# A change to a kernel

A Trainium2 kernel in Tile for eight cores. Each change is traced through the code before it is run; then its result is given, and at the end why.

## The inputs

From the reference program:

~~~python
kernel_name = 'mk_adaln_d2_jaxref_r8_0a9a56'
~~~

The reference program's inputs, by name, type and shape, before any split over the cores:

~~~text
L0_attn_x: bfloat16 [4, 512, 128]
L0_attn_Wqkv: bfloat16 [384, 128]
L0_attn_Wout: bfloat16 [128, 128]
L0_attn_bout: bfloat16 [128]
L0_ffn_rms_w: bfloat16 [128]
L0_ffn_gate_w: bfloat16 [8, 128]
L0_ffn_W1: bfloat16 [8, 128, 512]
L0_ffn_b1: bfloat16 [8, 512]
L0_ffn_W2: bfloat16 [8, 512, 128]
L0_ffn_b2: bfloat16 [8, 128]
L0_c: bfloat16 [4, 128]
L0_wmod: bfloat16 [128, 768]
L1_attn_past_states: bfloat16 [2, 1, 256, 128]
L1_attn_Wq: bfloat16 [128, 128]
L1_attn_bq: bfloat16 [128]
L1_attn_Wk: bfloat16 [128, 128]
L1_attn_bk: bfloat16 [128]
L1_attn_Wv: bfloat16 [128, 128]
L1_attn_bv: bfloat16 [128]
L1_attn_Wo: bfloat16 [128, 128]
L1_attn_bo: bfloat16 [128]
L1_attn_Wrq: bfloat16 [128, 128]
L1_attn_brq: bfloat16 [128]
L1_attn_Wrk: bfloat16 [128, 128]
L1_attn_brk: bfloat16 [128]
L1_attn_Wrv: bfloat16 [128, 128]
L1_attn_brv: bfloat16 [128]
L1_attn_Wg: bfloat16 [256, 128]
L1_attn_bg: bfloat16 [128]
L1_ffn_Wg: bfloat16 [128, 8]
L1_ffn_W1: bfloat16 [8, 128, 512]
L1_ffn_W3: bfloat16 [8, 128, 512]
L1_ffn_W2: bfloat16 [8, 512, 128]
L1_c: bfloat16 [4, 128]
L1_wmod: bfloat16 [128, 768]
~~~

## The kernel

This version passes the check below.

~~~python
import contextlib
import numpy as np
import concourse.bass as bass
import concourse.tile as tile
from concourse import mybir
from concourse.libnrt import (
    PhysicalAddress,
    get_dma_mask_from_physical,
    logical_to_physical_core_id,
)
F32 = mybir.dt.float32
BF = mybir.dt.bfloat16
FH = mybir.dt.float16
ALU = mybir.AluOpType
ACTF = mybir.ActivationFunctionType
AX = mybir.AxisListType
SCALE = 8.0 ** -0.5
NEG = -1.0e30
def input_shard_spec():
    b = ("core_a", "core_b")
    return {
        "L0_attn_x": (b, None, None),
        "L0_c": (b, None),
        "L1_c": (b, None),
    }
def _tables():
    cols = {}
    parts = []
    off = 0
    def add(name, a):
        nonlocal off
        a = np.asarray(a, np.float32)
        cols[name] = (off, a.shape[1])
        parts.append(a)
        off += a.shape[1]
    p = np.arange(128)
    r = p % 32
    add("ident", np.eye(128))
    add("sgq", -1.0 * ((r >= 8) & (r < 16))[:, None])
    sk = -1.0 * ((r >= 16) & (r < 24))
    add("sgk", np.stack([sk + (r == 24), sk + (r == 25)], 1))
    add("hm", np.stack([p // 32 == j for j in range(4)], 1))
    add("aug", np.stack([r == 24, r == 25], 1))
    add("e0", np.broadcast_to(p[:, None] == 0, (128, 128)))
    add("iota8", np.broadcast_to(np.arange(8), (128, 8)))
    mk = np.zeros((2, 128, 64), np.float32)
    mq = np.zeros((2, 128, 256), np.float32)
    for c in range(2):
        a = np.arange(64)
        mk[c] = np.where(p[:, None] <= 2 * a[None] + c, 0.0, NEG)
        mq[c] = np.where(np.arange(256)[None] <= 2 * p[:, None] + c, 0.0, NEG)
    common = np.concatenate(parts, 1)
    return common, cols, np.concatenate([mk, mq], 2)
def kernel(tc, ins, outs):
    nc = tc.nc
    out = outs[0]
    V, S, G, T = nc.vector, nc.scalar, nc.gpsimd, nc.tensor
    common, cols, percore = _tables()
    groups = [list(range(8))]
    NCOM = common.shape[1]
    com_d = nc.inline_tensor(common, name="com_tab")
    per_d = nc.inline_tensor(percore, name="per_tab")
    pid = nc.partition_id()
    par = pid % 2
    st = contextlib.ExitStack()
    with st:
        wp = st.enter_context(tc.sbuf_pool(name="w", bufs=1))
        sp = st.enter_context(tc.sbuf_pool(name="s", bufs=2))
        pmx = st.enter_context(tc.psum_pool(name="pmx", bufs=3))
        pex = st.enter_context(tc.psum_pool(name="pex", bufs=2))
        po = st.enter_context(tc.psum_pool(name="po", bufs=1))
        pm = st.enter_context(tc.psum_pool(name="pm", bufs=2))
        def bmx():
            return pmx.tile([128, 512], F32, name="mx")
        def bex():
            return pex.tile([128, 512], F32, name="ex")
        def misc(dt=F32):
            return pm.tile([128, 512 if dt == F32 else 1024], dt, name="misc")
        x0 = ins["L0_attn_x"]
        SY = nc.sync
        def load(name, shape, ap, eng=None, dt=BF):
            t = wp.tile(shape, dt, name=name)
            (eng or SY).dma_start(out=t[:], in_=ap)
            return t
        def col(name, v, eng=None):
            return load(name, [128, 1], v.rearrange("(d o) -> d o", o=1), eng)
        xf = load("xf", [128, 4, 128], x0[0].rearrange("(t p) d -> p t d", p=128))
        com = load("com", [128, NCOM], com_d[:, :], S, F32)
        c0 = load("c0", [128, 1], ins["L0_c"].rearrange("o k -> k o"))
        wqkv = load("wqkv", [128, 3, 128], ins["L0_attn_Wqkv"].rearrange("(s e) d -> e s d", s=3), S)
        wmod0 = load("wmod0", [128, 768], ins["L0_wmod"][:, :])
        per = load("per", [128, 320], per_d[bass.ds(par, 1)].rearrange("o p f -> (o p) f"), G, F32)
        xo = load("xo", [128, 2, 128], x0[0].rearrange("(b a c) d -> a c b d", c=2, b=2)[:, bass.ds(par, 1)].rearrange("a c b d -> a (c b) d"), G)
        wout = load("wout", [128, 128], ins["L0_attn_Wout"][:, :])
        gatew = load("gatew", [8, 128], ins["L0_ffn_gate_w"][:, :])
        bout_bc = load("bout_bc", [128, 128], ins["L0_attn_bout"].rearrange("(o d) -> o d", o=1).to_broadcast([128, 128]))
        rmsw = col("rmsw", ins["L0_ffn_rms_w"])
        past = load("past", [128, 4, 128], ins["L1_attn_past_states"].rearrange("q b (t p) d -> p (q b t) d", p=128))
        wl = {}
        c1 = load("c1", [128, 1], ins["L1_c"].rearrange("o k -> k o"))
        wmod1 = load("wmod1", [128, 768], ins["L1_wmod"][:, :])
        for n in ("Wrk", "Wrv", "Wq", "Wk", "Wv", "Wo", "Wrq"):
            wl[n] = load("l1" + n, [128, 128], ins["L1_attn_" + n][:, :])
        wg2 = load("wg2", [128, 2, 128], ins["L1_attn_Wg"].rearrange("(s d) e -> d s e", s=2))
        bl = {}
        for n in ("bv", "bo", "brv", "bg"):
            bl[n] = col("l1" + n, ins["L1_attn_" + n])
        wgate1 = load("wgate1", [128, 8], ins["L1_ffn_Wg"][:, :])
        b1p = wp.tile([128, 512], BF, name="b1p")
        b2p = wp.tile([128, 1024], BF, name="b2p")
        biasq = wp.tile([128, 2, 512], BF, name="biasq")
        mh = wp.tile([128, 8], F32, name="mh")
        G.memset(mh[:], -0.5)
        mpl_s, mpl_r, mpad = [], [], []
        for blk in range(2):
            a = wp.tile([128, 4, 4, 32], FH, name=f"mpls{blk}")
            V.memset(a[:], 0.0)
            mpl_s.append(a)
            a = wp.tile([128, 4, 4, 32], FH, name=f"mplr{blk}")
            V.memset(a[:], 0.0)
            mpl_r.append(a)
            a = wp.tile([128, 128], FH, name=f"mpad{blk}")
            V.memset(a[:], 0.0)
            mpad.append(a)
        pts = []
        for i in range(8):
            t = wp.tile([128, 512], FH, name=f"pt{i}")
            if i < 4:
                G.memset(t[:].rearrange("p (a k) -> p a k", a=2)[:, :, 0:64], 0.0)
            else:
                G.memset(t[:, 0:64], 0.0)
            pts.append(t)
        pt_n = [0]
        def next_pt(kind):
            pt_n[0] += 1
            return pts[pt_n[0] % 4 + 4 * kind] if kind < 2 else pts[pt_n[0] % 8]
        va0 = wp.tile([128, 4, 16, 17], FH, name="va0")
        var = wp.tile([128, 4, 16, 17], FH, name="var")
        va1 = wp.tile([128, 4, 16, 17], FH, name="va1")
        for a in (va0, var, va1):
            V.memset(a[:, :, :, 16:17], 1.0)
        V.memset(b1p[:], 0.0)
        V.memset(b2p[:], 0.0)
        V.memset(biasq[:], 0.0)
        w1 = load("w1", [128, 8, 512], ins["L0_ffn_W1"].rearrange("e d f -> d e f"))
        w2 = load("w2", [128, 8, 4, 128], ins["L0_ffn_W2"].rearrange("e (f c) d -> f e c d", c=4))
        SY.dma_start(out=b1p[0:8, :], in_=ins["L0_ffn_b1"][:, :])
        SY.dma_start(out=b2p[0:1, :], in_=ins["L0_ffn_b2"].rearrange("(o e) d -> o (e d)", o=1))
        for i, n in enumerate(("bq", "brq")):
            for r in range(3):
                SY.dma_start(out=biasq[0:1, i].rearrange("p (h z) -> p h z", z=32)[:, :, 8 * r:8 * r + 8],
                             in_=ins["L1_attn_" + n].rearrange("(o h e) -> o h e", o=1, e=8))
        f1 = load("f1", [128, 8, 512], ins["L1_ffn_W1"].rearrange("e d f -> d e f"))
        def tab(name):
            o, n = cols[name]
            return com[:, o:o + n]
        hT1 = wp.tile([128, 2, 2, 128], FH, name="hT1")
        hTp = wp.tile([128, 2, 2, 128], FH, name="hTp")
        every = wp.tile([128, 8, 256], BF, name="every")
        V.memset(every[:], 0.0)
        cc = st.enter_context(tc.collective(replica_groups=groups, shared_outs=[hTp[:], every[:]], sems=3))
        sem_x = cc.sems[0:2]
        sem_g = cc.sems[2]
        idf = tab("ident")
        idb = wp.tile([128, 128], BF, name="idb")
        V.tensor_copy(idb[:], idf)
        sgq, sgk, aug, iota8, hm = tab("sgq"), tab("sgk"), tab("aug"), tab("iota8"), tab("hm")
        acopy = lambda o, i: S.activation(o, i, ACTF.Copy)
        idh = wp.tile([128, 128], FH, name="idh")
        acopy(idh[:], idf)
        mkb = wp.tile([128, 64], BF, name="mkb")
        mqb = wp.tile([128, 256], BF, name="mqb")
        e0 = wp.tile([128, 128], BF, name="e0")
        def rstd(ms_ap, n, eps, nm):
            v = sp.tile([128, n], F32, name=f"v{n}{nm}")
            V.tensor_scalar(v[:], ms_ap, eps, None, ALU.add)
            r = sp.tile([128, n], F32, name=f"r{n}{nm}")
            G.tensor_tensor(r[:], v[:], mh[:, 0:n], ALU.pow)
            return r
        def stats(aps, nm):
            n = len(aps)
            bs = sp.tile([128, n, 6], F32, name=f"bs{n}{nm}")
            mv = sp.tile([128, n, 2], F32, name=f"mv{n}{nm}")
            for i, a in enumerate(aps):
                V.bn_stats(bs[:, i], a)
                V.bn_aggr(mv[:, i], bs[:, i])
            return mv
        def lnorm(dst_list, aps, nm):
            mv = stats(aps, nm)
            r = rstd(mv[:, :, 1], len(aps), 1e-5, nm)
            for i, a in enumerate(aps):
                V.tensor_scalar(dst_list[i], a, mv[:, i, 0:1], r[:, i:i + 1], ALU.subtract, ALU.mult)
        zf = wp.tile([128, 4, 128], F32, name="zf")
        lnorm([zf[:, i] for i in range(4)], [xf[:, i] for i in range(4)], "a")
        def mods(ct, wm, nm):
            sg = sp.tile([128, 1], F32, name="sg")
            S.activation(sg[:], ct[:], ACTF.Tanh, scale=0.5)
            sc = sp.tile([128, 1], F32, name="sc")
            hc = sp.tile([128, 1], F32, name="hc")
            V.tensor_scalar(hc[:], ct[:], 0.5, None, ALU.mult)
            V.scalar_tensor_tensor(sc[:], sg[:], 1.0, hc[:], ALU.add, ALU.mult)
            s3 = wp.tile([128, 3], BF, name="s3" + nm)
            rs = sp.tile([128, 1], F32, name="rs_")
            V.tensor_copy(s3[:, 0:1], sc[:])
            V.tensor_tensor(rs[:], sc[:], s3[:, 0:1], ALU.subtract)
            V.tensor_copy(s3[:, 1:2], rs[:])
            V.tensor_tensor(s3[:, 2:3], rs[:], s3[:, 1:2], ALU.subtract)
            ps = misc()
            for s in range(6):
                for k in range(3):
                    T.matmul(ps[:, s:s + 1], wm[:, s * 128:(s + 1) * 128], s3[:, k:k + 1], start=(k == 0), stop=(k == 2))
            mt = wp.tile([128, 6], F32, name="mt" + nm)
            V.tensor_copy(mt[:], ps[:, 0:6])
            V.tensor_scalar(mt[:, 1:2], mt[:, 1:2], 1.0, None, ALU.add)
            V.tensor_scalar(mt[:, 4:5], mt[:, 4:5], 1.0, None, ALU.add)
            mr = wp.tile([128, 4, 128], F32, name="mr" + nm)
            ps = misc()
            for k in range(3):
                T.matmul(ps[:, 0:512], s3[:, k:k + 1].to_broadcast([128, 128]), wm[:, 256:768], start=(k == 0), stop=(k == 2))
            S.activation(mr[:].rearrange("p s d -> p (s d)"), ps[:], ACTF.Copy)
            V.tensor_scalar(mr[:, 2], mr[:, 2], 1.0, None, ALU.add)
            def clampg(g, n):
                a = sp.tile([128, n], F32, name=f"cga{n}")
                b = sp.tile([128, n], F32, name=f"cgb{n}")
                V.tensor_scalar(b[:], g, -0.25, None, ALU.min)
                V.scalar_tensor_tensor(a[:], g, 0.25, b[:], ALU.max, ALU.subtract)
                V.scalar_tensor_tensor(a[:], g, 0.0, a[:], ALU.is_ge, ALU.mult)
                V.tensor_tensor(g, a[:], b[:], ALU.add)
            clampg(mr[:, 0], 128)
            clampg(mr[:, 3], 128)
            clampg(mt[:, 2:3], 1)
            return mt, mr
        mt0, mr0 = mods(c0, wmod0, "0")
        def replicate(name, src, eng):
            t = wp.tile([128, 4, 4, 32], BF, name=name)
            G.memset(t[:, :, :, 24:32], 0.0)
            for r in range(3):
                eng(t[:, :, :, 8 * r:8 * r + 8], src.rearrange("p (g j e) -> p g j e", g=4, j=4))
            return t
        def trps(src, n=128):
            ps = misc(BF)
            T.transpose(ps[:, 0:n], src, idb[0:n, 0:n])
            return ps[:, 0:n]
        wq0 = replicate("wq0", trps(wqkv[:, 0]), acopy)
        wk0 = replicate("wk0", trps(wqkv[:, 1]), acopy)
        wv0 = wp.tile([128, 128], BF, name="wv0")
        acopy(wv0[:], trps(wqkv[:, 2]))
        woutT = wp.tile([128, 128], F32, name="woutT")
        acopy(woutT[:], trps(wout[:]))
        gwT = wp.tile([128, 8], F32, name="gwT")
        acopy(gwT[:], trps(gatew[:], 8))
        gcopy = lambda o, i: G.tensor_copy(o, i)
        gcopy(mqb[:], per[:, 64:320])
        gcopy(mkb[:], per[:, 0:64])
        gcopy(e0[:], tab("e0"))
        b2x = b2p
        G.tensor_scalar(b2x[:], b2p[:], 2.0, None, ALU.mult)
        wrk1 = replicate("wrk1", wl["Wrk"][:], gcopy)
        wk1 = replicate("wk1", wl["Wk"][:], gcopy)
        wq1 = replicate("wq1", wl["Wq"][:], gcopy)
        wrq1 = replicate("wrq1", wl["Wrq"][:], gcopy)
        wo1 = wp.tile([128, 128], F32, name="wo1")
        gcopy(wo1[:], wl["Wo"][:])
        wgt = wp.tile([128, 8], F32, name="wgt")
        gcopy(wgt[:], wgate1[:])
        def ksplit(dst, ps, p):
            n = ps.shape[1]
            t = sp.tile([128, 512], FH, name="kst")
            S.activation(t[:, 0:n], ps, ACTF.Identity, bias=aug[:, p:p + 1])
            V.scalar_tensor_tensor(dst, t[:, 0:n], sgk[:, p:p + 1], ps, ALU.mult, ALU.add)
        def vsplit(va, kb, n, ps):
            v = ps.rearrange("p (k h e) -> p k h e", k=n, h=16)
            for k in range(n):
                S.activation(va[:, kb + k, :, 0:8], v[:, k], ACTF.Copy)
                V.tensor_tensor(va[:, kb + k, :, 8:16], v[:, k], va[:, kb + k, :, 0:8], ALU.subtract)
        def qsplit(ps):
            t = sp.tile([128, 512], FH, name="qst")
            S.activation(t[:], ps, ACTF.Copy)
            q = sp.tile([128, 4, 128], FH, name="qs")
            V.scalar_tensor_tensor(q[:].rearrange("p g q -> p (g q)"), t[:], sgq[:, 0:1], ps, ALU.mult, ALU.add)
            return q
        def attn_max(key, st_, kz, P, causal, blk):
            qs = st_["q"]
            mpl = (mpl_s if P == 1 else mpl_r)[blk]
            cq = sp.tile([128, 4, 128], FH, name="cq")
            st_["cq"] = cq
            small = causal and blk == 0
            for un in range(8 if small else 16):
                b = bmx()
                if small:
                    for i in range(2):
                        h = 2 * un + i
                        T.matmul(b[:, 256 * i:256 * i + 256], idb[:], mqb[:], start=True, stop=False)
                        T.matmul(b[:, 256 * i:256 * i + 256], qs[:, h // 4], kz[:, h, 0:256], start=False, stop=True)
                    h0, n = 2 * un, 2
                else:
                    h0, n = un, 1
                    if causal:
                        T.matmul(b[:, 256:512], idb[:], mqb[:], start=True, stop=False)
                        T.matmul(b[:, 256:512], qs[:, h0 // 4], kz[:, h0, 256:512], start=False, stop=True)
                        T.matmul(b[:, 0:256], qs[:, h0 // 4], kz[:, h0, 0:256], start=True, stop=True)
                    else:
                        T.matmul(b[:], qs[:, h0 // 4], kz[:, h0], start=True, stop=True)
                g, j = h0 // 4, h0 % 4
                if P == 2:
                    V.tensor_reduce(mpl[:, g, j, 24:26], b[:].rearrange("p (q t) -> p q t", q=2), AX.X, ALU.max, negate=True)
                else:
                    V.tensor_reduce(mpl[:, g, j:j + n, 24], b[:].rearrange("p (a t) -> p a t", a=n), AX.X, ALU.max, negate=True)
                if (h0 + n) % 8 == 0:
                    mps = misc()
                    for i, k in enumerate((g - 1, g)):
                        T.matmul(mps[:, i * 128:(i + 1) * 128], mpl[:, k].rearrange("p j z -> p (j z)"), idh[:], start=True, stop=True)
                    V.tensor_tensor(cq[:, g - 1:g + 1], mps[:, 0:256].rearrange("p (g q) -> p g q", q=128), qs[:, g - 1:g + 1], ALU.add)
                yield
        def attn_exp(key, st_, kz, va, P, causal, blk):
            cq = st_["cq"]
            t1 = sp.tile([128, 2, 2, 16, 8], F32, name="t1")[:, 0:P]
            small = causal and blk == 0
            kind = (0 if small else 1) if causal else 2
            for p in range(P):
                ot = po.tile([128, 512], F32, name="o")
                o = ot[:, 0:272].rearrange("p (h e) -> p h e", h=16)
                pend = []
                for un in range(8 if small or P == 2 else 16):
                    if small:
                        pcs = [(256 * i + 128 * s, 2 * un + i, 1 - s, 64 * (1 - s)) for i in range(2) for s in range(2)]
                    elif causal:
                        pcs = [(128 * s, un, 3 - s, 64 * (s == 0)) for s in range(4)]
                    elif P == 2:
                        pcs = [(256 * i + 128 * s, 2 * un + i, 2 * p + s, 0) for i in range(2) for s in range(2)]
                    else:
                        pcs = [(128 * s, un, s, 0) for s in range(4)]
                    b = bex()
                    for c_, h, kb, q0 in pcs:
                        diag = causal and kb >= (0 if small else 2)
                        T.matmul(b[:, c_ + q0:c_ + 128], kz[:, h, kb * 128:(kb + 1) * 128], cq[:, h // 4, q0:128], start=True, stop=not diag)
                        if diag:
                            T.matmul(b[:, c_ + q0:c_ + q0 + 64], idb[:], mkb[:], start=False, stop=True)
                    pt = next_pt(kind)
                    if small:
                        v = lambda t: t[:].rearrange("p (a k) -> p a k", a=2)[:, :, 64:256]
                    elif causal:
                        v = lambda t: t[:, 64:512]
                    else:
                        v = lambda t: t[:]
                    S.activation(v(pt), v(b), ACTF.Exp, scale=SCALE)
                    def pv(pcs=pcs, pt=pt):
                        hs_ = [x[1] for x in pcs]
                        for k, (c_, h, kb, q0) in enumerate(pcs):
                            T.matmul(o[:, h], pt[:, c_:c_ + 128], va[:, kb, h], start=(k == 0 or hs_[k - 1] != h),
                                     stop=(k == len(pcs) - 1 or hs_[k + 1] != h))
                    pend.append(pv)
                    if len(pend) > 2:
                        pend.pop(0)()
                    yield
                for f_ in pend:
                    f_()
                rc = sp.tile([128, 16], F32, name="rc")
                V.reciprocal(rc[:], o[:, :, 16])
                V.tensor_tensor(t1[:, p].rearrange("p l h e -> p h l e"), o[:, :, 0:16].rearrange("p h (l e) -> p h l e", l=2),
                                rc[:].unsqueeze(2).unsqueeze(3).to_broadcast([128, 16, 2, 8]), ALU.mult)
                yield
            ps = misc()
            n = 2 * P
            tv = t1.rearrange("p a l h e -> p (a l) (h e)")
            for k in range(n):
                T.matmul(ps[:, 0:128], tv[:, k], idf, start=(k == 0), stop=(k == n - 1))
            st_["c"] = ps[:, 0:128]
            yield
        tp = misc()
        for i in range(4):
            T.transpose(tp[:, i * 128:(i + 1) * 128], zf[:, i], idf)
        hf = wp.tile([128, 512], F32, name="hf")
        hTs = wp.tile([128, 2, 512], FH, name="hTs")
        V.tensor_scalar(hf[:], tp[:], mt0[:, 1:2], mt0[:, 0:1], ALU.mult, ALU.add)
        acopy(hTs[:, 0], hf[:])
        V.tensor_tensor(hTs[:, 1], hf[:], hTs[:, 0], ALU.subtract)
        hq = wp.tile([128, 2, 2, 128], FH, name="hq")
        for l in range(2):
            V.tensor_copy(hq[:, l], hTs[:, l].rearrange("p (b a c) -> p c b a", c=2, b=2)[:, bass.ds(par, 1)].rearrange("p c b a -> p (c b) a"))
        def keys(ks, kz, w, parts, off, n, aug_half, key, eng):
            for g in range(4):
                b = bex()
                for k, a in enumerate(parts):
                    T.matmul(b[:, 0:n], w[:, g].rearrange("p j z -> p (j z)"), a, start=(k == 0), stop=(k == len(parts) - 1))
                if aug_half:
                    for p in range(2):
                        ksplit(ks[:, g, 256 * p:256 * p + 256], b[:, 256 * p:256 * p + 256], p)
                else:
                    ksplit(ks[:, g, off:off + n], b[:, 0:n], 0)
                yield
                variants(kz, ks, range(4 * g, 4 * g + 4), off, n, eng)
                yield
        def variants(kz, ks, hs, c0_, n, eng):
            for h in hs:
                if eng(h) == "act":
                    S.activation(kz[:, h, c0_:c0_ + n], ks[:, h // 4, c0_:c0_ + n], ACTF.Copy, scale=hm[:, h % 4:h % 4 + 1])
                else:
                    V.tensor_scalar(kz[:, h, c0_:c0_ + n], ks[:, h // 4, c0_:c0_ + n], hm[:, h % 4:h % 4 + 1], None, ALU.mult)
        mixed = lambda h: "act" if h % 4 == 3 else "dve"
        def values(va, kb, w, parts):
            ps = misc()
            for i, pl in enumerate(parts):
                for k, a in enumerate(pl):
                    T.matmul(ps[:, i * 128:(i + 1) * 128], a, w, start=(k == 0), stop=(k == len(pl) - 1))
            vsplit(va, kb, len(parts), ps[:, 0:128 * len(parts)])
        ks0 = wp.tile([128, 4, 512], FH, name="ks0")
        kz0 = wp.tile([128, 16, 512], FH, name="kz0")
        kzr = wp.tile([128, 16, 512], FH, name="kzr")
        kz1 = kz0
        xb = wp.tile([128, 2, 128], F32, name="xb")
        gab = wp.tile([128, 128], F32, name="gab")
        V.tensor_tensor(gab[:], mr0[:, 0], bout_bc[:], ALU.mult)
        for blk in range(2):
            V.tensor_tensor(xb[:, blk], xo[:, blk], gab[:], ALU.add)
        rmsf = wp.tile([128, 1], F32, name="rmsf")
        V.tensor_copy(rmsf[:], rmsw[:])
        ksr = wp.tile([128, 4, 512], FH, name="ksr")
        prep = {}
        def prep_gen():
            prep["m1"] = mods(c1, wmod1, "1")
            yield
            tp = misc(BF)
            for i in range(4):
                T.transpose(tp[:, i * 128:(i + 1) * 128], past[:, i], idb[:])
            pT = wp.tile([128, 512], BF, name="pT")
            acopy(pT[:], tp[:, 0:512])
            yield
            yield from keys(ksr, kzr, wrk1, [pT[:]], 0, 512, True, "KR", lambda h: "dve")
            values(var, 0, wl["Wrv"][:], [[pT[:, kb * 128:(kb + 1) * 128]] for kb in range(4)])
            bf = wp.tile([128, 4], F32, name="bf")
            for i, n in enumerate(("bv", "bo", "brv", "bg")):
                V.tensor_copy(bf[:, i:i + 1], bl[n][:])
            bop = wp.tile([128, 1], F32, name="bop")
            ps = misc()
            T.matmul(ps[:, 0:1], wl["Wo"][:], bl["bv"][:], start=True, stop=True)
            V.tensor_tensor(bop[:], ps[:, 0:1], bf[:, 1:2], ALU.add)
            bgh = wp.tile([128, 1], F32, name="bgh")
            V.tensor_scalar(bgh[:], bf[:, 3:4], 0.5, None, ALU.mult)
            prep["bop"], prep["bgh"], prep["brv"] = bop, bgh, bf[:, 2:3]
            yield
        x1 = wp.tile([128, 2, 128], F32, name="x1")
        x2 = wp.tile([128, 2, 128], F32, name="x2")
        x3 = wp.tile([128, 2, 128], F32, name="x3")
        def bc_mask(m8, pool):
            r = []
            for i in range(2):
                bv = pool()[:].rearrange("p (e q) -> p e q", e=4)
                for e in range(4):
                    T.matmul(bv[:, e], m8[:, 4 * i + e:4 * i + e + 1].to_broadcast([128, 128]), idh[:], start=True, stop=True)
                r.append(bv)
            return r
        def top8(lps):
            lg = sp.tile([128, 8], F32, name="lg")
            V.tensor_copy(lg[:], lps)
            v8 = sp.tile([128, 8], F32, name="v8")
            i8 = sp.tile([128, 8], mybir.dt.uint32, name="i8")
            V.max(v8[:], lg[:])
            V.max_index(i8[:], v8[:], lg[:])
            i8f = sp.tile([128, 8], F32, name="i8f")
            V.tensor_copy(i8f[:], i8[:])
            return lg, v8, i8f
        def exchange(blk):
            for arm in tc.SwitchCoreId([mybir.EngineType.Pool], n=512):
                lg = arm.logical
                peer = lg - lg % 8 + ((lg % 8) ^ 1)
                pd = logical_to_physical_core_id(peer, arm.node_id_4, trn_type="TRN2")
                ps_ = logical_to_physical_core_id(lg, arm.node_id_4, trn_type="TRN2")
                pa = PhysicalAddress.from_phys(pd)
                mask = get_dma_mask_from_physical(ps_, pd)
                cc.remote_dma(hTp[:, blk], hT1[:, blk], remote_sem=sem_x[blk], pid=pa.pnc, routing_id=pa.rid, dma_engine_mask=mask)
        def l0_query(st_, blk):
            ps = misc()
            for g in range(4):
                for l in range(2):
                    T.matmul(ps[:, g * 128:(g + 1) * 128], wq0[:, g].rearrange("p j z -> p (j z)"), hq[:, l, blk], start=(l == 0), stop=(l == 1))
            st_["q"] = qsplit(ps[:])
        def l0_tail(st_, blk):
            ct = sp.tile([128, 128], F32, name="ct")
            acopy(ct[:], st_["c"])
            yield
            ps = misc()
            T.matmul(ps[:, 0:128], ct[:], woutT[:], start=True, stop=True)
            yield
            t = sp.tile([128, 128], F32, name="t0")
            V.tensor_tensor(t[:], ps[:, 0:128], mr0[:, 0], ALU.mult)
            V.tensor_tensor(x1[:, blk], t[:], xb[:, blk], ALU.add)
            z = sp.tile([128, 128], F32, name="z")
            lnorm([z[:]], [x1[:, blk]], "b")
            yield
            V.tensor_tensor(z[:], z[:], mr0[:, 2], ALU.mult)
            V.tensor_tensor(z[:], z[:], mr0[:, 1], ALU.add)
            mv = stats([z[:]], "c")
            ms = sp.tile([128, 1], F32, name="ms")
            V.scalar_tensor_tensor(ms[:], mv[:, 0, 0:1], mv[:, 0, 0:1], mv[:, 0, 1:2], ALU.mult, ALU.add)
            r = rstd(ms[:], 1, 1e-6, "c")
            yield
            zh = sp.tile([128, 128], F32, name="zh")
            V.tensor_scalar(zh[:], z[:], r[:], None, ALU.mult)
            yield
            tp = misc()
            T.transpose(tp[:, 0:128], zh[:], idf)
            xn = sp.tile([128, 128], F32, name="xn")
            S.activation(xn[:], tp[:, 0:128], ACTF.Copy, scale=rmsf[:])
            yield
            xs = sp.tile([128, 2, 128], FH, name="xs")
            V.tensor_copy(xs[:, 0], xn[:])
            V.tensor_tensor(xs[:, 1], xn[:], xs[:, 0], ALU.subtract)
            yield
            ps = misc()
            T.matmul(ps[:, 0:8], xn[:], gwT[:], start=True, stop=True)
            lg, v8, i8f = top8(ps[:, 0:8])
            yield
            nm = sp.tile([128, 1], F32, name="nm")
            V.tensor_scalar(nm[:], v8[:, 0:1], -1.0, None, ALU.mult)
            ex = sp.tile([128, 8], F32, name="ex")
            se = sp.tile([128, 1], F32, name="se")
            S.activation(ex[:], lg[:], ACTF.Exp, bias=nm[:], accum_out=se[:])
            rs = sp.tile([128, 1], F32, name="rs")
            V.reciprocal(rs[:], se[:])
            mp = mpad[blk]
            V.tensor_scalar(mp[:, 0:8], iota8, i8f[:, 0:1], None, ALU.is_equal)
            mw = sp.tile([128, 8], F32, name="mw")
            V.tensor_scalar(mw[:], mp[:, 0:8], rs[:], 0.5, ALU.mult, ALU.mult)
            yield
            mb = bc_mask(mp[:, 0:8], bmx)
            mbs = sp.tile([128, 8, 128], FH, name="mbs")
            for i in range(2):
                acopy(mbs[:, 4 * i:4 * i + 4], mb[i])
            yield
            ps = misc()
            T.matmul(ps[:, 0:128], mp[:], idh[:], start=True, stop=True)
            mT = sp.tile([128, 128], FH, name="mT")
            acopy(mT[:], ps[:, 0:128])
            yield
            xm = sp.tile([128, 2, 8, 128], FH, name="xm")
            for l in range(2):
                V.tensor_tensor(xm[:, l], mbs[:], xs[:, l].unsqueeze(1).to_broadcast([128, 8, 128]), ALU.mult)
            yield
            hp = misc()
            for fc in range(4):
                for e in range(8):
                    for l in range(2):
                        T.matmul(hp[:, fc * 128:(fc + 1) * 128], w1[:, e].rearrange("p (f c) -> p c f", c=4)[:, fc], xm[:, l, e], start=(e == 0 and l == 0), stop=False)
                T.matmul(hp[:, fc * 128:(fc + 1) * 128], b1p[:].rearrange("p (f c) -> p c f", c=4)[:, fc], mT[:], start=False, stop=True)
                yield
            th = sp.tile([128, 512], F32, name="th")
            S.activation(th[:], hp[:], ACTF.Tanh, scale=0.5)
            hsf = sp.tile([128, 512], F32, name="hsf")
            V.scalar_tensor_tensor(hsf[:], th[:], 1.0, hp[:], ALU.add, ALU.mult)
            hs = sp.tile([128, 2, 4, 128], FH, name="hs")
            hsv = hs[:].rearrange("p l c q -> p l (c q)")
            acopy(hsv[:, 0], hsf[:])
            V.tensor_tensor(hsv[:, 1], hsf[:], hsv[:, 0], ALU.subtract)
            yield
            b = [bmx(), bmx()]
            for g in range(2):
                T.matmul(b[g][:], e0[:], b2x[:, 512 * g:512 * g + 512], start=True, stop=False)
                for l in range(2):
                    for fc in range(4):
                        T.matmul(b[g][:].rearrange("p (e d) -> p e d", e=4), hs[:, l, fc], w2[:, 4 * g:4 * g + 4, fc], start=False, stop=(l == 1 and fc == 3))
                    yield
            bv = lambda e: b[e // 4][:, (e % 4) * 128:(e % 4 + 1) * 128]
            acc = [sp.tile([128, 128], F32, name=f"acc{i}") for i in range(2)]
            for k in range(2):
                V.tensor_scalar(acc[k][:], bv(k), mw[:, k:k + 1], None, ALU.mult)
            for e in range(2, 8):
                V.scalar_tensor_tensor(acc[e % 2][:], bv(e), mw[:, e:e + 1], acc[e % 2][:], ALU.mult, ALU.add)
            V.tensor_tensor(acc[1][:], acc[0][:], acc[1][:], ALU.add)
            t = sp.tile([128, 128], F32, name="t0")
            V.tensor_tensor(t[:], acc[1][:], mr0[:, 3], ALU.mult)
            V.tensor_tensor(x2[:, blk], t[:], x1[:, blk], ALU.add)
            yield
            z1 = sp.tile([128, 128], F32, name="z")
            lnorm([z1[:]], [x2[:, blk]], "d")
            yield
            tp = misc()
            T.transpose(tp[:, 0:128], z1[:], idf)
            yield
            h1 = sp.tile([128, 128], F32, name="h1")
            mt1 = prep["m1"][0]
            V.tensor_scalar(h1[:], tp[:, 0:128], mt1[:, 1:2], mt1[:, 0:1], ALU.mult, ALU.add)
            V.tensor_copy(hT1[:, blk, 0], h1[:])
            V.tensor_tensor(hT1[:, blk, 1], h1[:], hT1[:, blk, 0], ALU.subtract)
            exchange(blk)
            yield
        def adv(g, n=1000):
            for _ in range(n):
                try:
                    next(g)
                except StopIteration:
                    return
        def merge(*jobs):
            tot = max(n for _, n in jobs)
            done = [0] * len(jobs)
            for t in range(1, tot + 1):
                for i, (g, n) in enumerate(jobs):
                    while done[i] * tot < n * t:
                        adv(g, 1)
                        done[i] += 1
        A = [{}, {}]
        f3, f2 = w1, w2
        ks1 = ks0
        def key_part(part, src):
            c_ = slice(128 * part, 128 * part + 128)
            b = bex()
            for g in range(4):
                for l in range(2):
                    T.matmul(b[:, g * 128:(g + 1) * 128], wk1[:, g].rearrange("p j z -> p (j z)"), src[:, l], start=(l == 0), stop=(l == 1))
            t = sp.tile([128, 512], FH, name="kst")
            S.activation(t[:], b[:], ACTF.Identity, bias=aug[:, 0:1])
            V.scalar_tensor_tensor(ks1[:, :, c_], t[:].rearrange("p (g k) -> p g k", g=4), sgk[:, 0:1], b[:].rearrange("p (g k) -> p g k", g=4), ALU.mult, ALU.add)
            yield
            kv = kz1[:].rearrange("p (g j) k -> p j g k", j=4)
            for j in range(4):
                if j == 3:
                    S.activation(kv[:, j, :, c_], ks1[:, :, c_], ACTF.Copy, scale=hm[:, j:j + 1])
                else:
                    V.tensor_scalar(kv[:, j, :, c_], ks1[:, :, c_], hm[:, j:j + 1], None, ALU.mult)
            yield
        def val_part(part, src):
            values(va1, part, wl["Wv"][:], [[src[:, l] for l in range(2)]])
        yo = wp.tile([128, 2, 128], BF, name="yo")
        def qproj(w, parts, bi):
            ps = misc()
            for g in range(4):
                for k, a in enumerate(parts):
                    T.matmul(ps[:, g * 128:(g + 1) * 128], w[:, g].rearrange("p j z -> p (j z)"), a, start=(k == 0), stop=False)
                T.matmul(ps[:, g * 128:(g + 1) * 128], biasq[:, bi, g * 128:(g + 1) * 128], e0[:], start=False, stop=True)
            return qsplit(ps[:])
        def l1_mid(st_, blk):
            bop = prep["bop"]
            ct = sp.tile([128, 128], F32, name="ct")
            acopy(ct[:], st_["c"])
            yield
            ps = misc()
            T.matmul(ps[:, 0:128], wo1[:], ct[:], start=True, stop=True)
            yield
            oT = sp.tile([128, 128], F32, name="oT")
            V.tensor_scalar(oT[:], ps[:, 0:128], bop[:], None, ALU.add)
            os_ = sp.tile([128, 2, 128], FH, name="os")
            V.tensor_copy(os_[:, 0], oT[:])
            V.tensor_tensor(os_[:, 1], oT[:], os_[:, 0], ALU.subtract)
            st_["q"] = qproj(wrq1, [os_[:, 0], os_[:, 1]], 1)
            st_["oT"], st_["os"] = oT, os_
            yield
        def l1_mix(st_, blk):
            oT, os_ = st_["oT"], st_["os"]
            mt1, bgh, brv = prep["m1"][0], prep["bgh"], prep["brv"]
            rT = sp.tile([128, 128], F32, name="rT")
            V.tensor_scalar(rT[:], st_["c"], 0.5, brv, ALU.mult, ALU.add)
            rTh = sp.tile([128, 128], FH, name="rTh")
            V.tensor_copy(rTh[:], rT[:])
            yield
            ps = misc()
            for l in range(2):
                T.matmul(ps[:, 0:128], wg2[:, 0], os_[:, l], start=(l == 0), stop=False)
            T.matmul(ps[:, 0:128], wg2[:, 1], rTh[:], start=False, stop=True)
            tg = sp.tile([128, 128], F32, name="tg")
            S.activation(tg[:], ps[:, 0:128], ACTF.Tanh, scale=0.5, bias=bgh[:])
            yield
            df = sp.tile([128, 128], F32, name="df")
            V.tensor_tensor(df[:], rT[:], oT[:], ALU.subtract)
            V.scalar_tensor_tensor(df[:], tg[:], 1.0, df[:], ALU.add, ALU.mult)
            V.scalar_tensor_tensor(df[:], df[:], 0.5, oT[:], ALU.mult, ALU.add)
            mx = sp.tile([128, 128], F32, name="mx")
            V.tensor_scalar(mx[:], df[:], mt1[:, 2:3], None, ALU.mult)
            yield
            tp = misc()
            T.transpose(tp[:, 0:128], mx[:], idf)
            yield
            V.tensor_tensor(x3[:, blk], x2[:, blk], tp[:, 0:128], ALU.add)
            z = sp.tile([128, 128], F32, name="z")
            lnorm([z[:]], [x3[:, blk]], "e")
            yield
            tp = misc()
            T.transpose(tp[:, 0:128], z[:], idf)
            yield
            xf3 = sp.tile([128, 128], F32, name="xn")
            V.tensor_scalar(xf3[:], tp[:, 0:128], mt1[:, 4:5], mt1[:, 3:4], ALU.mult, ALU.add)
            xn = sp.tile([128, 128], FH, name="xn3")
            acopy(xn[:], xf3[:])
            yield
            ps = misc()
            T.matmul(ps[:, 0:8], xf3[:], wgt[:], start=True, stop=True)
            lg, v8, i8f = top8(ps[:, 0:8])
            yield
            dd = sp.tile([128, 1], F32, name="dd")
            V.tensor_tensor(dd[:], v8[:, 0:1], v8[:, 1:2], ALU.subtract)
            th = sp.tile([128, 1], F32, name="th1")
            S.activation(th[:], dd[:], ACTF.Tanh, scale=0.5)
            wa = sp.tile([128, 1], F32, name="wa")
            V.tensor_scalar(wa[:], th[:], 0.5, 0.5, ALU.mult, ALU.add)
            wb = sp.tile([128, 1], F32, name="wb")
            V.tensor_scalar(wb[:], th[:], -0.5, 0.5, ALU.mult, ALU.add)
            ma = sp.tile([128, 8], F32, name="ma")
            V.tensor_scalar(ma[:], iota8, i8f[:, 0:1], wa[:], ALU.is_equal, ALU.mult)
            mb_ = sp.tile([128, 8], F32, name="mb_")
            V.tensor_scalar(mb_[:], iota8, i8f[:, 1:2], wb[:], ALU.is_equal, ALU.mult)
            m8 = sp.tile([128, 8], FH, name="m8")
            V.tensor_tensor(m8[:], ma[:], mb_[:], ALU.add)
            yield
            mb = bc_mask(m8[:], bmx)
            xm = sp.tile([128, 2, 8, 128], FH, name="xm")[:, 0]
            for i in range(2):
                V.tensor_tensor(xm[:, 4 * i:4 * i + 4], mb[i], xn[:].unsqueeze(1).to_broadcast([128, 4, 128]), ALU.mult)
            st_["xn"], st_["xm"] = xn, xm
            yield
        def l1_ffn(st_, blk):
            xn, xm = st_["xn"], st_["xm"]
            yt = po.tile([128, 512], F32, name="o")
            y = yt[:, 0:128]
            for e in range(8):
                b1, b3 = bex(), bmx()
                for fc in range(4):
                    T.matmul(b1[:, fc * 128:(fc + 1) * 128], f1[:, e].rearrange("p (f c) -> p c f", c=4)[:, fc], xn[:], start=True, stop=True)
                yield
                for fc in range(4):
                    T.matmul(b3[:, fc * 128:(fc + 1) * 128], f3[:, e].rearrange("p (f c) -> p c f", c=4)[:, fc], xm[:, e], start=True, stop=True)
                sl = sp.tile([128, 512], F32, name="th")
                S.activation(sl[:], b1[:], ACTF.Silu)
                g = sp.tile([128, 4, 128], FH, name="g")
                V.tensor_tensor(g[:].rearrange("p c q -> p (c q)"), b3[:], sl[:], ALU.mult)
                yield
                for fc in range(4):
                    T.matmul(y, g[:, fc], f2[:, e, fc], start=(e == 0 and fc == 0), stop=(e == 7 and fc == 3))
                yield
            t = sp.tile([128, 128], F32, name="t0")
            V.tensor_tensor(t[:], y, prep["m1"][1][:, 3], ALU.mult)
            V.tensor_tensor(yo[:, blk], t[:], x3[:, blk], ALU.add)
            yield
        B = [{}, {}]
        def l1_query(blk):
            B[blk]["q"] = qproj(wq1, [hT1[:, blk, l] for l in range(2)], 0)
        def l1_keys(blk):
            yield from key_part(2 * blk, hT1[:, blk])
            if not blk:
                l1_query(blk)
                yield
            cc.wait_inc(sem_x[blk], 16, acquire=[hTp[:, blk]])
            yield from key_part(2 * blk + 1, hTp[:, blk])
        def l1_late():
            yield
            l1_query(1)
            for blk in range(2):
                yield
                val_part(2 * blk, hT1[:, blk])
                yield
                val_part(2 * blk + 1, hTp[:, blk])
        def l1_back(blk):
            yield from attn_exp("", B[blk], kz1, va1, 1, False, blk)
            yield from l1_mid(B[blk], blk)
        def l1_rec(blk):
            yield from attn_exp("", B[blk], kzr, var, 2, False, blk)
            yield from l1_mix(B[blk], blk)
        def l0_vals():
            values(va0, 0, wv0[:], [[hTs[:, l, kb * 128:(kb + 1) * 128] for l in range(2)] for kb in range(4)])
            yield
        def l0_back(blk):
            yield from attn_exp("", A[blk], kz0, va0, 1, True, blk)
            yield from l0_tail(A[blk], blk)
        k0 = keys(ks0, kz0, wk0, [hTs[:, 0], hTs[:, 1]], 0, 512, False, "", mixed)
        l0_query(A[0], 0)
        adv(k0, 2)
        m0 = attn_max("", A[0], kz0, 1, True, 0)
        m1 = attn_max("", A[1], kz0, 1, True, 1)
        adv(m0, 2)
        adv(k0, 2)
        adv(m0, 2)
        l0_query(A[1], 1)
        adv(l0_vals())
        adv(k0, 2)
        b0, b1 = l0_back(0), l0_back(1)
        merge((m0, 2), (b0, 2))
        adv(k0, 2)
        merge((m0, 2), (b0, 2))
        adv(m0), adv(k0)
        merge((m1, 8), (b0, 4))
        pg = prep_gen()
        merge((m1, 8), (b0, 7), (b1, 8))
        merge((b1, 8), (b0, 6), (pg, 2))
        merge((b0, 13), (b1, 13), (pg, 4))
        adv(b0, 2)
        merge((b1, 4), (b0, 4))
        adv(b0)
        q0 = l1_keys(0)
        merge((b1, 6), (q0, 6), (pg, 5))
        adv(q0), adv(pg), adv(b1)
        SY.dma_start(out=f3[:], in_=ins["L1_ffn_W3"].rearrange("e d f -> d e f"))
        SY.dma_start(out=f2[:], in_=ins["L1_ffn_W2"].rearrange("e (f c) d -> f e c d", c=4))
        adv(l1_keys(1))
        m0, m1 = attn_max("", B[0], kz1, 1, False, 0), attn_max("", B[1], kz1, 1, False, 1)
        e0_, e1_ = l1_back(0), l1_back(1)
        merge((m0, 8), (l1_late(), 6))
        merge((m0, 8), (e0_, 8))
        merge((m1, 8), (e0_, 9))
        merge((m1, 4), (e0_, 6))
        adv(e0_)
        merge((m1, 4), (e1_, 5))
        adv(m1)
        m0 = attn_max("", B[0], kzr, 2, False, 0)
        merge((m0, 8), (e1_, 12))
        r0, r1 = l1_rec(0), l1_rec(1)
        merge((m0, 4), (e1_, 6))
        adv(e1_)
        merge((m0, 4), (r0, 4))
        adv(m0)
        m1 = attn_max("", B[1], kzr, 2, False, 1)
        merge((m1, 8), (r0, 9))
        merge((m1, 8), (r0, 8), (r1, 4))
        adv(m1)
        merge((r1, 15), (r0, 10))
        adv(r0)
        f0, f1_ = l1_ffn(B[0], 0), l1_ffn(B[1], 1)
        merge((f0, 22), (r1, 11))
        adv(r1), adv(f0)
        adv(f1_)
        outv = out.rearrange("b (k a c) d -> b a c k d", c=2, k=2)
        nc.sync.dma_start(out=outv[0][:, 0], in_=yo[:])
        for arm in tc.SwitchCoreId([mybir.EngineType.Pool], n=512):
            lg = arm.logical
            rk = lg % 8
            if rk != 0:
                pd = logical_to_physical_core_id(lg - rk, arm.node_id_4, trn_type="TRN2")
                ps_ = logical_to_physical_core_id(lg, arm.node_id_4, trn_type="TRN2")
                pa = PhysicalAddress.from_phys(pd)
                mask = get_dma_mask_from_physical(ps_, pd)
                cc.remote_dma(every[:, rk], yo[:].rearrange("p k d -> p (k d)"), remote_sem=sem_g, pid=pa.pnc, routing_id=pa.rid, dma_engine_mask=mask)
            else:
                cc.wait_inc(sem_g, 16 * 3 + 8 * 4, acquire=[every[:]])
        ev = every[:].rearrange("p (b c) (k d) -> p b c k d", c=2, k=2)
        nc.sync.dma_start(out=outv[0][:, 1], in_=ev[:, 0, 1])
        for i in range(2, 8):
            b, k = i // 2, i % 2
            (nc.sync if k else S).dma_start(out=out.rearrange("b (k a c) d -> b k a c d", c=2, k=2)[b, k], in_=ev[:, b, :, k])
~~~

## The check

Each version is built for the chip and then run in the instruction-level simulator with its race detector on. The run must end, and the outputs must be finite and agree with the reference within bounds. A version can fail by a data race, a semaphore race, a deadlock, NaN or inf, wrong values, a read of memory that it has not written, or a refusal by the build. The simulator fills memory that was never written with NaN and refuses most reads of bytes that still belong to an earlier tile. Tile gives a tile its slot at its first write; tiles of one tag take their slots in the order in which the code first writes them, while other ready work may be reordered; a deadlock over slots is found when the kernel is built.

## Change 1, to the kernel above

~~~diff
--- before.py
+++ after.py
@@ -109,8 +109,6 @@
         b1p = wp.tile([128, 512], BF, name="b1p")
         b2p = wp.tile([128, 1024], BF, name="b2p")
         biasq = wp.tile([128, 2, 512], BF, name="biasq")
-        mh = wp.tile([128, 8], F32, name="mh")
-        G.memset(mh[:], -0.5)
         mpl_s, mpl_r, mpad = [], [], []
         for blk in range(2):
             a = wp.tile([128, 4, 4, 32], FH, name=f"mpls{blk}")
@@ -140,8 +138,8 @@
         for a in (va0, var, va1):
             V.memset(a[:, :, :, 16:17], 1.0)
         V.memset(b1p[:], 0.0)
-        V.memset(b2p[:], 0.0)
-        V.memset(biasq[:], 0.0)
+        G.memset(b2p[:], 0.0)
+        G.memset(biasq[:], 0.0)
         w1 = load("w1", [128, 8, 512], ins["L0_ffn_W1"].rearrange("e d f -> d e f"))
         w2 = load("w2", [128, 8, 4, 128], ins["L0_ffn_W2"].rearrange("e (f c) d -> f e c d", c=4))
         SY.dma_start(out=b1p[0:8, :], in_=ins["L0_ffn_b1"][:, :])
@@ -157,7 +155,7 @@
         hT1 = wp.tile([128, 2, 2, 128], FH, name="hT1")
         hTp = wp.tile([128, 2, 2, 128], FH, name="hTp")
         every = wp.tile([128, 8, 256], BF, name="every")
-        V.memset(every[:], 0.0)
+        G.memset(every[:].bitcast(F32), 0.0)
         cc = st.enter_context(tc.collective(replica_groups=groups, shared_outs=[hTp[:], every[:]], sems=3))
         sem_x = cc.sems[0:2]
         sem_g = cc.sems[2]
@@ -172,9 +170,9 @@
         mqb = wp.tile([128, 256], BF, name="mqb")
         e0 = wp.tile([128, 128], BF, name="e0")
         def rstd(ms_ap, n, eps, nm):
+            r = sp.tile([128, n], F32, name=f"r{n}{nm}")
             v = sp.tile([128, n], F32, name=f"v{n}{nm}")
             V.tensor_scalar(v[:], ms_ap, eps, None, ALU.add)
-            r = sp.tile([128, n], F32, name=f"r{n}{nm}")
             G.tensor_tensor(r[:], v[:], mh[:, 0:n], ALU.pow)
             return r
         def stats(aps, nm):
@@ -188,8 +186,13 @@
         def lnorm(dst_list, aps, nm):
             mv = stats(aps, nm)
             r = rstd(mv[:, :, 1], len(aps), 1e-5, nm)
+            if nm == "a":
+                G.tensor_scalar(one[:], r[:, 0:1], 0.0, 1.0, ALU.mult, ALU.add)
             for i, a in enumerate(aps):
                 V.tensor_scalar(dst_list[i], a, mv[:, i, 0:1], r[:, i:i + 1], ALU.subtract, ALU.mult)
+        one = wp.tile([128, 1], F32, name="one")
+        mh = wp.tile([128, 8], F32, name="mh")
+        G.memset(mh[:], -0.5)
         zf = wp.tile([128, 4, 128], F32, name="zf")
         lnorm([zf[:, i] for i in range(4)], [xf[:, i] for i in range(4)], "a")
         def mods(ct, wm, nm):
@@ -249,12 +252,12 @@
         acopy(woutT[:], trps(wout[:]))
         gwT = wp.tile([128, 8], F32, name="gwT")
         acopy(gwT[:], trps(gatew[:], 8))
-        gcopy = lambda o, i: G.tensor_copy(o, i)
+        gcopy = lambda o, i: G.tensor_scalar(o, i, one[:], None, ALU.mult)
         gcopy(mqb[:], per[:, 64:320])
         gcopy(mkb[:], per[:, 0:64])
         gcopy(e0[:], tab("e0"))
-        b2x = b2p
-        G.tensor_scalar(b2x[:], b2p[:], 2.0, None, ALU.mult)
+        e2 = wp.tile([128, 128], BF, name="e2")
+        G.tensor_scalar(e2[:], tab("e0"), 2.0, None, ALU.mult)
         wrk1 = replicate("wrk1", wl["Wrk"][:], gcopy)
         wk1 = replicate("wk1", wl["Wk"][:], gcopy)
         wq1 = replicate("wq1", wl["Wq"][:], gcopy)
@@ -451,12 +454,11 @@
                 r.append(bv)
             return r
         def top8(lps):
-            lg = sp.tile([128, 8], F32, name="lg")
-            V.tensor_copy(lg[:], lps)
+            lg = lps
             v8 = sp.tile([128, 8], F32, name="v8")
             i8 = sp.tile([128, 8], mybir.dt.uint32, name="i8")
-            V.max(v8[:], lg[:])
-            V.max_index(i8[:], v8[:], lg[:])
+            V.max(v8[:], lg)
+            V.max_index(i8[:], v8[:], lg)
             i8f = sp.tile([128, 8], F32, name="i8f")
             V.tensor_copy(i8f[:], i8[:])
             return lg, v8, i8f
@@ -490,9 +492,9 @@
             yield
             V.tensor_tensor(z[:], z[:], mr0[:, 2], ALU.mult)
             V.tensor_tensor(z[:], z[:], mr0[:, 1], ALU.add)
-            mv = stats([z[:]], "c")
             ms = sp.tile([128, 1], F32, name="ms")
-            V.scalar_tensor_tensor(ms[:], mv[:, 0, 0:1], mv[:, 0, 0:1], mv[:, 0, 1:2], ALU.mult, ALU.add)
+            zq = sp.tile([128, 128], F32, name="zq")
+            S.activation(zq[:], z[:], ACTF.Square, scale=128.0 ** -0.5, accum_out=ms[:])
             r = rstd(ms[:], 1, 1e-6, "c")
             yield
             zh = sp.tile([128, 128], F32, name="zh")
@@ -515,7 +517,7 @@
             V.tensor_scalar(nm[:], v8[:, 0:1], -1.0, None, ALU.mult)
             ex = sp.tile([128, 8], F32, name="ex")
             se = sp.tile([128, 1], F32, name="se")
-            S.activation(ex[:], lg[:], ACTF.Exp, bias=nm[:], accum_out=se[:])
+            S.activation(ex[:], lg, ACTF.Exp, bias=nm[:], accum_out=se[:])
             rs = sp.tile([128, 1], F32, name="rs")
             V.reciprocal(rs[:], se[:])
             mp = mpad[blk]
@@ -538,34 +540,52 @@
                 V.tensor_tensor(xm[:, l], mbs[:], xs[:, l].unsqueeze(1).to_broadcast([128, 8, 128]), ALU.mult)
             yield
             hp = misc()
-            for fc in range(4):
+            hs = sp.tile([128, 2, 4, 128], FH, name="hs")
+            hsv = hs[:].rearrange("p l c q -> p l (c q)")
+            th = sp.tile([128, 512], F32, name="th")
+            hsf = sp.tile([128, 512], F32, name="hsf")
+            def w1_part(fc):
                 for e in range(8):
                     for l in range(2):
                         T.matmul(hp[:, fc * 128:(fc + 1) * 128], w1[:, e].rearrange("p (f c) -> p c f", c=4)[:, fc], xm[:, l, e], start=(e == 0 and l == 0), stop=False)
+                    if e == 3:
+                        yield
                 T.matmul(hp[:, fc * 128:(fc + 1) * 128], b1p[:].rearrange("p (f c) -> p c f", c=4)[:, fc], mT[:], start=False, stop=True)
                 yield
-            th = sp.tile([128, 512], F32, name="th")
-            S.activation(th[:], hp[:], ACTF.Tanh, scale=0.5)
-            hsf = sp.tile([128, 512], F32, name="hsf")
-            V.scalar_tensor_tensor(hsf[:], th[:], 1.0, hp[:], ALU.add, ALU.mult)
-            hs = sp.tile([128, 2, 4, 128], FH, name="hs")
-            hsv = hs[:].rearrange("p l c q -> p l (c q)")
-            acopy(hsv[:, 0], hsf[:])
-            V.tensor_tensor(hsv[:, 1], hsf[:], hsv[:, 0], ALU.subtract)
+            def silu_half(k):
+                c_ = slice(256 * k, 256 * k + 256)
+                S.activation(th[:, c_], hp[:, c_], ACTF.Tanh, scale=0.5)
+                V.scalar_tensor_tensor(hsf[:, c_], th[:, c_], 1.0, hp[:, c_], ALU.add, ALU.mult)
+                acopy(hsv[:, 0, c_], hsf[:, c_])
+                V.tensor_tensor(hsv[:, 1, c_], hsf[:, c_], hsv[:, 0, c_], ALU.subtract)
+            yield from w1_part(0)
+            yield from w1_part(1)
+            silu_half(0)
+            yield from w1_part(2)
+            yield from w1_part(3)
+            silu_half(1)
             yield
             b = [bmx(), bmx()]
-            for g in range(2):
-                T.matmul(b[g][:], e0[:], b2x[:, 512 * g:512 * g + 512], start=True, stop=False)
-                for l in range(2):
-                    for fc in range(4):
-                        T.matmul(b[g][:].rearrange("p (e d) -> p e d", e=4), hs[:, l, fc], w2[:, 4 * g:4 * g + 4, fc], start=False, stop=(l == 1 and fc == 3))
-                    yield
+            for k in range(2):
+                for g in range(2):
+                    if k == 0:
+                        T.matmul(b[g][:], e2[:], b2p[:, 512 * g:512 * g + 512], start=True, stop=False)
+                    for l in range(2):
+                        for fc in (2 * k, 2 * k + 1):
+                            T.matmul(b[g][:].rearrange("p (e d) -> p e d", e=4), hs[:, l, fc], w2[:, 4 * g:4 * g + 4, fc], start=False, stop=(k == 1 and l == 1 and fc == 3))
+                        yield
             bv = lambda e: b[e // 4][:, (e % 4) * 128:(e % 4 + 1) * 128]
             acc = [sp.tile([128, 128], F32, name=f"acc{i}") for i in range(2)]
+            ys = sp.tile([128, 4, 128], F32, name="ys")
+            for e in range(4):
+                S.activation(ys[:, e], bv(4 + e), ACTF.Copy, scale=mw[:, 4 + e:5 + e])
             for k in range(2):
                 V.tensor_scalar(acc[k][:], bv(k), mw[:, k:k + 1], None, ALU.mult)
-            for e in range(2, 8):
+            for e in range(2, 4):
                 V.scalar_tensor_tensor(acc[e % 2][:], bv(e), mw[:, e:e + 1], acc[e % 2][:], ALU.mult, ALU.add)
+            V.tensor_tensor(ys[:, 0:2], ys[:, 0:2], ys[:, 2:4], ALU.add)
+            for k in range(2):
+                V.tensor_tensor(acc[k][:], acc[k][:], ys[:, k], ALU.add)
             V.tensor_tensor(acc[1][:], acc[0][:], acc[1][:], ALU.add)
             t = sp.tile([128, 128], F32, name="t0")
             V.tensor_tensor(t[:], acc[1][:], mr0[:, 3], ALU.mult)
@@ -779,12 +799,12 @@
         pg = prep_gen()
         merge((m1, 8), (b0, 7), (b1, 8))
         merge((b1, 8), (b0, 6), (pg, 2))
-        merge((b0, 13), (b1, 13), (pg, 4))
-        adv(b0, 2)
-        merge((b1, 4), (b0, 4))
+        merge((b1, 14), (b0, 17), (pg, 9))
+        adv(pg)
+        merge((b1, 8), (b0, 8))
         adv(b0)
         q0 = l1_keys(0)
-        merge((b1, 6), (q0, 6), (pg, 5))
+        merge((b1, 6), (q0, 6))
         adv(q0), adv(pg), adv(b1)
         SY.dma_start(out=f3[:], in_=ins["L1_ffn_W3"].rearrange("e d f -> d e f"))
         SY.dma_start(out=f2[:], in_=ins["L1_ffn_W2"].rearrange("e (f c) d -> f e c d", c=4))
~~~

### Trace

1. Hunks in order.
 - `mh` and its memset leave the top; `b2p` and `biasq` memsets move from V to G.
 - `every` is zeroed by G through `bitcast(F32)`.
 - `rstd` creates `r` before `v`.
 - `lnorm` "a" writes `one` from `r`; `one` and `mh` are created just before `zf`.
 - `gcopy` becomes a G multiply by `one`; `b2x` disappears and `e2` (2·e0) appears.
 - `top8` reads the logits straight from PSUM tag `misc`.
 - `ms` comes from a Square with `accum_out`, through new tile `zq`.
 - Exp reads `lg` in PSUM.
 - The FFN is split into `w1_part`, `silu_half` and a k-outer W2 loop; new tile `ys`.
 - The merge counts change.

2. Names. `rstd` reads `mh` and `lnorm` reads `one` as closures. The first call is `lnorm([zf[:, i]...], "a")`, and `one = wp.tile`, `mh = wp.tile` and `G.memset(mh[:], -0.5)` precede it. `one` = r·0+1, and r is (var+1e-5)^-0.5, finite, so `one` is 1.0 on all 128 partitions, written before any `gcopy`. For `r` before `v`: the slot comes at first write and the tags differ, so nothing changes.

3. Is `gcopy` legal and exact? It has one SBUF input, an fp32 [128,1] pointer scalar and an SBUF output. In `replicate` the output is `t[:, :, :, 8r:8r+8]`, [128,4,4,8], and the input has the same shape; both were operands of the old copy. Multiplying bf16 by 1.0 and storing bf16 returns the value; `per` and `wo1` likewise match a cast. No PSUM operand reaches G: every `acopy` call on `trps` stays on S. Each Pool read of `one` is of the same partitions, and Tile adds the dependency. Closed.

4. `every`: [128,8,256] bf16 is 4096 bytes a partition, which as fp32 is [128,8,128], the same bytes. The memset is still ahead of `tc.collective(... shared_outs=[hTp[:], every[:]])`, so its place relative to the remote writes is as it was. The `b2p` and `biasq` memsets come before the SY DMAs into them, as tracked writes.

5. Bias of W2. Formerly e0ᵀ·(2·b2p). Now `T.matmul(b[g][:], e2[:], b2p[:, 512 * g:...])` with e2 row 0 = 2 and b2p rows 1..127 = 0. The product is 2·b2 in both, and doubling is exact in bf16. `e2` is written by G from `com`. No `b2x` reader remains in the new lines.

6. Can `top8` read PSUM? `V.max` has one PSUM input; `V.max_index` takes `v8` in SBUF and `lg` in PSUM. The Trainium skill's PSUM page lets VectorE take at most one tensor input from PSUM and exempts the match-load and find-index pair. Outputs are in SBUF. Exp reads PSUM on S, with bias `nm` in SBUF. Could S and V read that bank together (`max_index` against Exp)? Each tile owns its bank and Tile serialises same-bank accesses of two engines inside one tensor. Closed.

7. Does the logits tile, now alive across a yield, deadlock `misc` (2 slots)? Its release needs max, max_index and Exp; Exp needs `nm`, from `v8`, from the same tile. None needs a later `misc` tile. A later first write may wait, but Exp stays ready. In `l1_mix` the returned `lg` is unused, so it is released after `max_index`.

8. `ms`: Σ (z·128^-0.5)² = mean(z²), equal to the old mean²+var. `zq` and `ms` are written before use; `accum_out` without a memset is the same form as `se`. Square is an activation function on S.

9. `hp` by hand. `w1_part(0)`: e=0,l=0 starts; e=0..3, yield, e=4..7, bias stop, yield. Parts 1, 2 and 3 are the same. All four groups lie in one bank; fc=2's start clears the bits of the bank, but groups 0 and 1 are closed and data stays. `silu_half(0)` reads columns 0:256, both groups stopped. PE's start on 256:384 against S/V reads of the same bank: same tile, so Tile serialises it. `silu_half(1)` reads 256:512 after part 3. `hs` columns 0:256 are fc 0,1 and 256:512 are fc 2,3.

10. W2 loop. k=0: g=0 start with e2, l=0 fc 0,1; l=1 fc 0,1; g=1 the same in its own bank. k=1: fc 2,3 with l 0,1; stop at l=1, fc=3, for each g. Each bank gets 1+8 matmuls, as before, all 512 columns covered. Interleaved groups are in different banks, so one start does not clear the other.

11. Combine. `ys[e]` = mw[4+e]·bv(4+e), e=0..3. acc0 takes 0,2; acc1 takes 1,3; ys0+=ys2, ys1+=ys3; each is added once, then acc0+acc1. All 8 experts appear once. The S scale is a [128,1] fp32 pointer, a form already used for `hm`.

12. Merge counts. `l0_tail` yields: 12 to `xm`, 8 for W1, 1, 8 for W2, 4 after: 33. b0 total 10+33=43. b0 had 2+2+4+7+6=21, i.e. tail 11; +17 gives tail 28, +8 ends it. `adv(b0)` precedes `q0`, so `hT1[:,0]` is written and exchange(0) is issued. b1: 16 of its 18 attention yields, +14 gives tail 12, +8 tail 20, +6 tail 26, then `adv(b1)`. Its reads of `kz0` thus precede `key_part` writes to `kz1 = kz0`. pg: 2+8+1=11 yields; 2+9=11, `adv(pg)` ends it; later `adv(pg)` only meets StopIteration. `prep["m1"]` exists before tail 33.

13. Slot cycles. `misc`: b0's `hp` lives from tail 13 to 21 while b1 takes transient tiles from the other slot; hp's remaining work needs `w1`, `xm`, `mT`, `b1p`, all earlier. `mx` (3): b0 holds 2 near tail 22–29 while b1's `bc_mask` wants two. The first takes the third slot and its `acopy` needs only that tile; b0's own matmuls also proceed without b1. b1 reaches its own pair after b0 has finished. `hs`, `th`, `hsf`, `ys`, `zq` each serve blk 0 and 1 from two slots. No cycle.

14. Space. Added: `zq` 2·512, `ys` 2·2048, `e2` 256, `one` 32; `lg` is dropped. That is about 5.3 KiB. The `w` pool sums to about 135,100 bytes and `s` to about 66,300, about 201,400 against about 212,800. It fits with over 11 KB.

15. Weighing. No fault was found. The riskiest new access is the PSUM logits read across a yield, closed by Exp depending only on `nm` from the same tile. Next is the half-bank read of `hp`, closed by finished groups and by same-bank serialisation. The forecast is a pass.

Verdict before the run: it passes the check (chance of passing: 83 in 100).

### Result

The version passed the check.

## Why change 1 passed

A near version read memory that it had not written, or went out of bounds:

~~~text
concourse.bass_interp.WorkerFailure: Worker process crashed during simulation: 2 (exit code 1), 3 (exit code 1), 4 (exit code 1), 5 (exit code 1), 6 (exit code 1), 7 (exit code 1), 8 (exit code 1)
Worker 2 raised RuntimeError: Attempt to read data for sbuf tensor every_229 (id: 58) accessed memory that's uninitialized
(The other workers' errors are in this exception's `raised`, and on stderr.)
~~~

From that version to this one:

~~~diff
--- before.py
+++ after.py
@@ -156,4 +156,5 @@
         hTp = wp.tile([128, 2, 2, 128], FH, name="hTp")
         every = wp.tile([128, 8, 256], BF, name="every")
+        G.memset(every[:].bitcast(F32), 0.0)
         cc = st.enter_context(tc.collective(replica_groups=groups, shared_outs=[hTp[:], every[:]], sems=3))
         sem_x = cc.sems[0:2]
~~~

The version could most easily have broken on `every`. The tail's `SwitchCoreId` arms send to `every[:, rk]` on rank 0 only; ranks 1 to 7 receive nothing there. After the join, unconditional DMAs on every core read `ev[:, 0, 1]`, which is slot 1, and `ev[:, b, :, k]` for b = 1 to 3, slots 2 to 7. On seven cores the only write to those bytes is `G.memset(every[:].bitcast(F32), 0.0)`. It covers 8·128 fp32, 4096 bytes a partition, which is all of `every`.

The near version lacks only that line. Its message names `every_229` as uninitialized and lists workers 2 to 8. That is likely ranks 1 to 7: rank 0's slots 1 to 7 come from the senders, and its unwritten slot 0 is never read. The message does not name the DMA.

The deciding rule is the check's: a DMA's read of never-written SBUF memory fails. The kernel before the change was protected by `V.memset(every[:], 0.0)`; moving it to G with a 4-byte view keeps the same bytes zeroed before `tc.collective`. The other rewrites hold too: each W2 bank still gets one bias matmul and eight products, and `one` and `mh` are created before the first `lnorm`.

The trace in hindsight. The forecast was right. Step 4 came nearest to the deciding point: it found the 4096 bytes equal and the memset still ahead of `tc.collective`, but never asked which cores read `every` without receiving into it, so the line's necessity went unstated, and step 15 ranked the PSUM logits riskiest instead. No step's conclusion proves false. The counts of step 12 (43 for b0, 11 for pg) and step 10 (1+8) recount. The `w` pool total in step 14 recounts to about 135,100; its `s` total recounts to about 65,800, some 500 bytes under the 66,300 given, which only widens the margin. Step 13 reasoned about slot order under a scheduler that may reorder; the pass settles that the build found no slot cycle. Safety of the PSUM reads on a chip was not run.

To carry over. When an initialising memset of a collective's receive buffer is moved or retyped, check that it still covers every byte that cores outside the receiving arm read after the join.
